# A change to a kernel

A Trainium2 kernel in Tile for eight cores. Each change is traced through the code before it is run; then its result is given, and at the end why.

## The inputs

From the reference program:

~~~python
kernel_name = 'mk_seq_postln_d1_jaxref_r4_7eecaf'
~~~

The reference program's inputs, by name, type and shape, before any split over the cores:

~~~text
L0_attn_x: bfloat16 [16, 512, 256]
L0_attn_qkv_w: bfloat16 [256, 768]
L0_attn_qkv_b: bfloat16 [768]
L0_attn_rq_w: bfloat16 [256, 64]
L0_attn_rq_b: bfloat16 [64]
L0_attn_rkv_w: bfloat16 [256, 128]
L0_attn_rkv_b: bfloat16 [128]
L0_attn_rout_w: bfloat16 [64, 256]
L0_attn_rout_b: bfloat16 [256]
L0_attn_out_w: bfloat16 [256, 256]
L0_attn_out_b: bfloat16 [256]
L0_attn_gl_w: bfloat16 [16, 1]
L0_attn_gr_w: bfloat16 [16, 1]
L0_ffn_w_up: bfloat16 [1024, 256]
L0_ffn_w_down: bfloat16 [256, 1024]
~~~

## The kernel

This version passes the check below.

~~~python
import numpy as np
import ml_dtypes
from concourse import bass, mybir
from concourse.libnrt import ArmIdentity, get_dma_mask_from_physical
from concourse.kernels.custom_comms.operand import DstId, remote_transfer
BF = mybir.dt.bfloat16
F32 = mybir.dt.float32
ACTF = mybir.ActivationFunctionType
OP = mybir.AluOpType
AX = mybir.AxisListType
ENG = mybir.EngineType
FORCE = False
PIECES = [(0, 0, 256), (0, 256, 256)] + [(1, 128 * m, 128) for m in range(4)]
def input_shard_spec():
    return {"L0_attn_x": (("core_a", "core_b", "hbm"), None, None)}
def _consts():
    bf = ml_dtypes.bfloat16
    p = np.arange(128)
    a = p[:, None]
    r = p[None, :]
    c = {}
    c["ident"] = np.eye(128)
    c["pool"] = (a // 8 == np.arange(16)[None, :])
    c["own"] = a < r
    prev = (a >= r) & ~((a == 0) & (r == 0))
    c["prev"] = prev
    c["blk"] = (a // 16 == r // 16)
    tok = np.arange(512)[None, :]
    c["lm"] = ((a % 64) < tok // 8)
    NEG = -1e30
    first = np.concatenate([np.zeros((128, 128), bool), (a < r).T], axis=1)
    rest = np.concatenate([prev.T, (a < r).T], axis=1)
    c["rm"] = np.where(np.concatenate([first, rest, rest, rest], axis=1), 0.0, NEG)
    lr = [np.tile(np.arange(64)[None, :] < (128 * n + a) // 8, (1, 2)) for n in range(4)]
    c["lrm"] = np.where(np.concatenate(lr, axis=1), 0.0, NEG)
    off, arrs, o = {}, [], 0
    for k, v in c.items():
        off[k] = (o, o + v.shape[1])
        o += v.shape[1]
        arrs.append(v.astype(np.float32))
    bfarr = np.concatenate(arrs, axis=1).astype(bf)
    km = (a // 16 == np.arange(8)[None, :]).astype(np.float32)
    sm = np.zeros((128, 4, 20), np.float32)
    sm[0, 0, :16] = 1
    sm[:8, 0, 16:] = 1
    sm = sm.reshape(128, 80)
    misc = np.zeros((128, 8), np.float32)
    misc[:, 0] = -0.5
    misc[:, 1] = 0.5
    misc[:, 2] = 1e-5
    misc[:, 3] = -16.0
    fparr = np.concatenate([km, sm, 1.0 - sm, misc, np.ones((128, 128))], axis=1).astype(np.float32)
    return bfarr, off, fparr
def _target(arm):
    base = arm.logical - arm.logical % 8
    for k in range(8):
        a = ArmIdentity(int(arm) // 8 * 8 + k, n=128)
        if a.logical == base:
            return a
    raise AssertionError
def _arrivals(arm):
    n = 0
    for k in range(8):
        a = int(arm) // 8 * 8 + k
        if a != int(arm):
            n += bin(get_dma_mask_from_physical(a, int(arm))).count("1")
    return n
def _bcast(ap, n, pos):
    l = [list(e) for e in ap.ap]
    l.insert(pos, [0, n])
    return bass.AP(ap.tensor, ap.offset, l)
def kernel(tc, ins, outs):
    nc = tc.nc
    x = ins["L0_attn_x"]
    out = outs[0]
    bfarr, off, fparr = _consts()
    cb_d = nc.inline_tensor(bfarr, name="cbf")
    cf_d = nc.inline_tensor(fparr, name="cfp")
    V, S, G, T = nc.vector, nc.scalar, nc.gpsimd, nc.tensor
    from contextlib import ExitStack
    with ExitStack() as es:
        cpool = es.enter_context(tc.sbuf_pool(name="cst", bufs=1))
        wk = es.enter_context(tc.sbuf_pool(name="wk", bufs=2))
        psS = es.enter_context(tc.psum_pool(name="psS", bufs=2))
        psA = es.enter_context(tc.psum_pool(name="psA", bufs=1))
        psG = es.enter_context(tc.psum_pool(name="psG", bufs=3))
        dpool = es.enter_context(tc.tile_pool(name="land", bufs=1, space=bass.MemoryType.DRAM))
        land = [dpool.tile([8, PIECES[i][2], 256], BF, name=f"ld{i}") for i in range(6)]
        ov = out.rearrange("(r b) s d -> b r s d", b=2)
        def ct(shape, dt, name):
            return cpool.tile(shape, dt, name=name)
        xt = ct([128, 2, 4, 256], BF, "xt")
        cb = ct([128, bfarr.shape[1]], BF, "cb")
        cf = ct([128, fparr.shape[1]], F32, "cf")
        wqkv = ct([128, 2, 768], BF, "wqkv")
        wl = ct([128, 2, 320], BF, "wl")
        brow = ct([8, 128], BF, "brow")
        bvr = ct([128, 320], BF, "bvr")
        wo = ct([128, 2, 256], BF, "wo")
        wr = ct([128, 256], BF, "wr")
        obr = ct([128, 256], BF, "obr")
        wun = ct([128, 2048], BF, "wun")
        wdn = ct([128, 2048], BF, "wdn")
        def W(k, v):
            return cb[:, off[k][0]:off[k][1]]
        zz = ct([128, 640], BF, "zz")
        V.memset(zz[:].bitcast(F32), 0.0)
        V.memset(brow[:], 0.0)
        nc.sync.dma_start(out=xt[:, 0], in_=x[0].rearrange("(m p) d -> p m d", p=128))
        e = off["prev"][0]
        nc.scalar.dma_start(out=cb[:, 0:e], in_=cb_d[:, 0:e])
        wq_v = ins["L0_attn_qkv_w"][:, :].rearrange("(k p) f -> p k f", p=128)
        nc.scalar.dma_start(out=wqkv[:, :, 256:512], in_=wq_v[:, :, 256:512])
        wrm = ct([128, 2], BF, "wrm")
        S.activation(out=wrm[:, 0:1], in_=zz[:, 0:1], func=ACTF.Exp)
        wps = psA.tile([128, 512], F32, name="wps", tag="A")
        for i in range(24):
            T.matmul(wps[:, 0:128], lhsT=zz[:, 0:128], rhs=zz[:, 128:256], start=True, stop=True)
        nc.sync.dma_start(out=brow[0:4, :], in_=ins["L0_attn_qkv_b"][0:512].rearrange("(c p) -> c p", p=128))
        nc.sync.dma_start(out=wqkv[:, :, 0:256], in_=wq_v[:, :, 0:256])
        nc.sync.dma_start(out=cf[:, 0:176], in_=cf_d[:, 0:176])
        nc.sync.dma_start(out=brow[4:5, 0:64], in_=ins["L0_attn_rq_b"][:].unsqueeze(0))
        nc.sync.dma_start(out=brow[5:6, 0:64], in_=ins["L0_attn_rkv_b"][0:64].unsqueeze(0))
        nc.sync.dma_start(out=wqkv[:, :, 512:768], in_=wq_v[:, :, 512:768])
        nc.sync.dma_start(out=bvr[:, 0:256], in_=ins["L0_attn_qkv_b"][512:768].partition_broadcast(128))
        nc.sync.dma_start(out=bvr[:, 256:320], in_=ins["L0_attn_rkv_b"][64:128].partition_broadcast(128))
        rkv_v = ins["L0_attn_rkv_w"][:, :].rearrange("(k p) f -> p k f", p=128)
        G.memset(wl[:, :, 64:256].rearrange("p k (a c) -> p k a c", a=3)[:, :, 0:3:2, :], 0.0)
        nc.gpsimd.dma_start(out=wl[:, :, 0:64], in_=ins["L0_attn_rq_w"][:, :].rearrange("(k p) f -> p k f", p=128))
        nc.gpsimd.dma_start(out=wl[:, :, 128:192], in_=rkv_v[:, :, 0:64])
        nc.gpsimd.dma_start(out=wl[:, :, 256:320], in_=rkv_v[:, :, 64:128])
        nc.sync.dma_start(out=xt[:, 1], in_=x[1].rearrange("(m p) d -> p m d", p=128))
        nc.sync.dma_start(out=wun[:].rearrange("p (t d) -> p t d", t=8), in_=ins["L0_ffn_w_up"][:, :].rearrange("(t p) d -> p t d", p=128))
        nc.sync.dma_start(out=cf[:, 176:], in_=cf_d[:, 176:])
        nc.sync.dma_start(out=wdn[:].rearrange("p (t d) -> p t d", t=2), in_=ins["L0_ffn_w_down"][:, :].rearrange("(t p) d -> p t d", p=128))
        grow = ct([2, 128], BF, "grow")
        for i, nm in ((0, "L0_attn_gl_w"), (1, "L0_attn_gr_w")):
            nc.sync.dma_start(out=grow[i:i + 1, :].rearrange("o (j e) -> o j e", e=16),
                              in_=_bcast(ins[nm][:, :].rearrange("e o -> o e"), 8, 1))
        nc.sync.dma_start(out=wo[:], in_=ins["L0_attn_out_w"][:, :].rearrange("(k p) f -> p k f", p=128))
        nc.sync.dma_start(out=cb[:, e:], in_=cb_d[:, e:])
        ident = W("ident", 0)
        own_m = W("own", 0)
        poolm = W("pool", 0)
        blk = W("blk", 0)
        lm = W("lm", 0)
        km_mask = cf[:, 0:8]
        smask = cf[:, 8:88].rearrange("p (m h) -> p m h", m=4)
        nsmask = cf[:, 88:168].rearrange("p (m h) -> p m h", m=4)
        misc = cf[:, 168:176]
        ones_f = cf[:, 176:304]
        xT = [ct([128, 2, 512], BF, f"xT{b}") for b in range(2)]
        plT = [ct([128, 2, 128], BF, f"plT{b}") for b in range(2)]
        qT = [ct([128, 2, 512], BF, f"qT{b}") for b in range(2)]
        kT = [ct([128, 2, 512], BF, f"kT{b}") for b in range(2)]
        kmk = [[ct([128, 8, 640], BF, f"kmk{b}{t}") for t in range(2)] for b in range(2)]
        vF = [ct([128, 5, 272], BF, f"vF{b}") for b in range(2)]
        rqT = ct([128, 2, 512], BF, "rqT")
        rkT = ct([128, 2, 64], BF, "rkT")
        rkb = ct([128, 2, 2, 128], BF, "rkb")
        rvb = ct([128, 2, 2, 34], BF, "rvb")
        dens = ct([128, 8, 20], F32, "dens")
        lo = ct([128, 8, 384], BF, "lo")
        lT = [ct([128, 3, 512], BF, f"lT{b}") for b in range(2)]
        uT = [ct([128, 2, 512], BF, f"uT{b}") for b in range(2)]
        bc = ct([128, 8], F32, "bc")
        for t in range(2):
            V.tensor_copy(out=kmk[0][t][:, :, 0:128], in_=_bcast(zz[:, 0:128], 8, 1))
        V.tensor_copy(out=kmk[1][0][:], in_=_bcast(zz[:], 8, 1))
        G.memset(rvb[:], 0.0)
        for jj in range(2):
            G.memset(rvb[64 * jj:64 * jj + 64, :, :, 17 * jj + 16:17 * jj + 17], 1.0)
        for b in range(2):
            G.memset(vF[b][:, 1:5, :].rearrange("p m (h e) -> p (m h) e", e=17)[:, :, 16:17], 1.0)
        G.memset(kmk[1][1][:].bitcast(F32), 0.0)
        for b in range(2):
            G.memset(vF[b][:, 0, :], 0.0)
        G.memset(lo[:, :, 320:384], 0.0)
        G.memset(lo[:, :, 320:321], 1.0)
        G.memset(wr[:], 0.0)
        G.memset(obr[:], 0.0)
        nc.sync.dma_start(out=wr[0:64, :], in_=ins["L0_attn_rout_w"][:, :])
        nc.sync.dma_start(out=wr[64:65, :], in_=ins["L0_attn_rout_b"][:].unsqueeze(0))
        nc.sync.dma_start(out=obr[64:65, :], in_=ins["L0_attn_out_b"][:].unsqueeze(0))
        def kmk_dma(b, t, q):
            for j in range(8):
                q[j % len(q)].dma_start(out=kmk[b][t][16 * j:16 * j + 16, j, 128:640], in_=kT[b][16 * j:16 * j + 16, t, :])
        def front(b):
            for k in range(2):
                px = psG.tile([128, 512], BF, name="px", tag="G")
                for m in range(4):
                    T.transpose(px[:, 128 * m:128 * m + 128], xt[:, b, m, 128 * k:128 * k + 128], ident)
                V.tensor_copy(out=xT[b][:, k, :], in_=px[:])
                if b == 1:
                    yield
            if b == 0:
                pb = psG.tile([128, 8], BF, name="pbc", tag="G")
                T.transpose(pb[:], brow[:], ident[0:8, 0:8])
                V.tensor_copy(out=bc[:, 0:6], in_=pb[:, 0:6])
            for t in range(2):
                pk = psG.tile([128, 512], F32, name="pk", tag="G")
                for k in range(2):
                    T.matmul(pk[:], lhsT=wqkv[:, k, 256 + 128 * t:384 + 128 * t], rhs=xT[b][:, k, :], start=k == 0, stop=k == 1)
                if b == 0 and t == 0:
                    S.activation(out=kT[b][:, t, :], in_=pk[:], func=ACTF.Identity, bias=bc[:, 2 + t:3 + t], scale=1.0)
                else:
                    V.tensor_scalar(out=kT[b][:, t, :], in0=pk[:], scalar1=bc[:, 2 + t:3 + t], scalar2=None, op0=OP.add)
                    if b == 1:
                        kmk_dma(b, t, [nc.sync])
                if b == 1:
                    yield
                pq = psG.tile([128, 512], F32, name="pq", tag="G")
                for k in range(2):
                    T.matmul(pq[:], lhsT=wqkv[:, k, 128 * t:128 * t + 128], rhs=xT[b][:, k, :], start=k == 0, stop=k == 1)
                if b == 0:
                    V.tensor_scalar(out=qT[b][:, t, :], in0=pq[:], scalar1=bc[:, t:t + 1], scalar2=None, op0=OP.add)
                    for j in (0, 5, 1, 6, 2, 7, 3, 4):
                        if j >= 5:
                            S.activation(out=kmk[b][t][:, j, 128:640], in_=kT[b][:, t, :], func=ACTF.Copy, scale=km_mask[:, j:j + 1])
                        else:
                            V.tensor_scalar(out=kmk[b][t][:, j, 128:640], in0=kT[b][:, t, :], scalar1=km_mask[:, j:j + 1], scalar2=None, op0=OP.mult)
                else:
                    V.tensor_scalar(out=qT[b][:, t, :], in0=pq[:], scalar1=bc[:, t:t + 1], scalar2=None, op0=OP.add)
                yield
            for m in range(4):
                pv = psG.tile([128, 256], F32, name="pv", tag="G")
                for k in range(2):
                    T.matmul(pv[:], lhsT=xT[b][:, k, 128 * m:128 * m + 128], rhs=wqkv[:, k, 512:768], start=k == 0, stop=k == 1)
                vv = vF[b][:, 1 + m, :].rearrange("p (h e) -> p h e", e=17)[:, :, 0:16]
                V.tensor_tensor(out=vv, in0=pv[:].rearrange("p (h e) -> p h e", e=16), in1=bvr[:, 0:256].rearrange("p (h e) -> p h e", e=16), op=OP.add)
                if m % 2:
                    yield
            pp = psG.tile([128, 2, 64], F32, name="pp", tag="G")
            for k in range(2):
                for m in range(4):
                    T.matmul(pp[:, k, 16 * m:16 * m + 16], lhsT=xt[:, b, m, 128 * k:128 * k + 128], rhs=poolm, start=True, stop=True)
            V.tensor_copy(out=plT[b][:, :, :].rearrange("p k (d l) -> p k d l", d=2), in_=_bcast(pp[:], 2, 2))
            pr = psG.tile([128, 512], F32, name="pr", tag="G")
            for k in range(2):
                T.matmul(pr[:], lhsT=wl[:, k, 0:128], rhs=xT[b][:, k, :], start=k == 0, stop=k == 1)
            V.tensor_scalar(out=rqT[:, b, :], in0=pr[:], scalar1=bc[:, 4:5], scalar2=None, op0=OP.add)
            yield
            prk = psG.tile([128, 128], F32, name="prk", tag="G")
            for k in range(2):
                T.matmul(prk[:, 0:64], lhsT=wl[:, k, 128:256], rhs=plT[b][:, k, 0:64], start=k == 0, stop=k == 1)
            for k in range(2):
                T.matmul(prk[:, 64:128], lhsT=plT[b][:, k, :], rhs=wl[:, k, 256:320], start=k == 0, stop=k == 1)
            V.tensor_scalar(out=rkT[:, b, :], in0=prk[:, 0:64], scalar1=0.125, scalar2=bc[:, 5:6], op0=OP.mult, op1=OP.add)
            for j in range(4):
                V.tensor_scalar(out=rkb[:, b, j // 2, 64 * (j % 2):64 * (j % 2) + 64], in0=rkT[:, b, :], scalar1=km_mask[:, j:j + 1], scalar2=None, op0=OP.mult)
            for jj in range(2):
                V.scalar_tensor_tensor(
                    out=rvb[64 * jj:64 * jj + 64, b, :, 17 * jj:17 * jj + 16],
                    in0=prk[64 * jj:64 * jj + 64, 64:128].rearrange("p (g j e) -> p g j e", j=2, e=16)[:, :, jj, :], scalar=0.125,
                    in1=bvr[64 * jj:64 * jj + 64, 256:320].rearrange("p (g j e) -> p g j e", j=2, e=16)[:, :, jj, :],
                    op0=OP.mult, op1=OP.add)
            yield
        def lat_scores(b):
            pls = []
            for p in range(2):
                pz = psG.tile([128, 512], F32, name="pz", tag="G")
                T.matmul(pz[:], lhsT=rkb[:, b, p, :], rhs=rqT[:, b, :], start=True, stop=True)
                pl = wk.tile([128, 512], BF, name=f"pl{p}")
                S.activation(out=pl[:], in_=pz[:], func=ACTF.Exp, scale=0.25)
                V.tensor_tensor(out=pl[:], in0=pl[:], in1=lm, op=OP.mult)
                pls.append(pl)
            return pls
        def scores(b, n, t, prev):
            ps = psS.tile([128, 1024], F32, name="ps", tag="S")
            c = 128 * n + (0 if prev else 128)
            for j in range(8):
                T.matmul(ps[:, 128 * j:128 * j + 128], lhsT=kmk[b][t][:, j, c:c + 128], rhs=qT[b][:, t, 128 * n:128 * n + 128], start=True, stop=True)
            pt = wk.tile([128, 1024], BF, name="pt", bufs=6)
            S.activation(out=pt[:], in_=ps[:], func=ACTF.Exp, bias=misc[:, 3:4], scale=0.25)
            pm = pt[:].rearrange("p (h r) -> p h r", h=8)
            if not prev and t == 1 and n in (0, 2, 3):
                G.affine_select(out=pm, in_=pm, pattern=[[0, 8], [1, 128]], base=-1, channel_multiplier=-1, compare_op=OP.is_ge, fill=0.0)
            elif prev:
                G.affine_select(out=pm, in_=pm, pattern=[[0, 8], [-128, 128]], base=-1, channel_multiplier=129, compare_op=OP.is_ge, fill=0.0)
            else:
                V.tensor_tensor(out=pm, in0=pm, in1=_bcast(own_m, 8, 1), op=OP.mult)
            return pt
        def av(b, n, t, tiles, pa):
            for j in range(8):
                h = 8 * t + j
                o = pa[:, 17 * h:17 * h + 17]
                if n > 0:
                    T.matmul(o, lhsT=tiles[1][:, 128 * j:128 * j + 128], rhs=vF[b][:, n, 17 * h:17 * h + 17], start=True, stop=False)
                T.matmul(o, lhsT=tiles[0][:, 128 * j:128 * j + 128], rhs=vF[b][:, 1 + n, 17 * h:17 * h + 17], start=n == 0, stop=True)
        def finish_block(b, n, pls, pa):
            for p in range(2):
                T.matmul(pa[:, 272 + 34 * p:306 + 34 * p], lhsT=pls[p][:, 128 * n:128 * n + 128], rhs=rvb[:, b, p, :], start=True, stop=True)
            hp = tc.high_priority(400)
            hp.__enter__()
            pav = pa[:, 0:340].rearrange("p (h e) -> p h e", e=17)
            dn = dens[:, 4 * b + n, :]
            V.tensor_tensor(out=dn, in0=pav[:, :, 16], in1=smask[:, n, :], op=OP.add)
            rc = wk.tile([128, 20], F32, name="rc")
            V.reciprocal(out=rc[:], in_=dn)
            V.tensor_tensor(out=lo[:, 4 * b + n, 0:320].rearrange("p (h e) -> p h e", e=16), in0=pav[:, :, 0:16], in1=_bcast(rc[:], 16, 2), op=OP.mult)
            hp.__exit__(None, None, None)
        def attention(b):
            pls = []
            pend = []
            pas = {}
            def flush():
                n, t, tiles = pend.pop(0)
                if t == 0:
                    pas[n] = psA.tile([128, 512], F32, name="pa", tag="A")
                av(b, n, t, tiles, pas[n])
                if t == 1:
                    finish_block(b, n, pls, pas[n])
            for n in range(4):
                for t in range(2):
                    if (n, t) == (1, 0):
                        pls.extend(lat_scores(b))
                    tiles = [scores(b, n, t, False)]
                    if n > 0:
                        tiles.append(scores(b, n, t, True))
                    pend.append((n, t, tiles))
                    if len(pend) > 2:
                        flush()
                    yield
            flush()
            flush()
            yield
        def flag(bs):
            w = 80 * len(bs)
            d = dens[:, 4 * bs[0]:4 * bs[0] + 4 * len(bs), :].rearrange("p m h -> p (m h)")
            hp = tc.high_priority(400)
            hp.__enter__()
            c1 = wk.tile([128, 160], BF, name="c1")
            V.tensor_scalar(out=c1[:, 0:w], in0=d, scalar1=1e-30, scalar2=None, op0=OP.is_ge)
            c2 = wk.tile([128, 160], BF, name="c2")
            V.scalar_tensor_tensor(out=c2[:, 0:w], in0=d, scalar=1e30, in1=c1[:, 0:w], op0=OP.is_le, op1=OP.mult)
            hp.__exit__(None, None, None)
            return c2, w
        def load_flag(c2, w):
            pf = psA.tile([1, 160], F32, name="pf", tag="A")
            T.matmul(pf[:, 0:w], lhsT=ones_b[:], rhs=c2[:, 0:w], start=True, stop=True)
            fi = wk.tile([1, 1], mybir.dt.int32, name="fi")
            with nc.allow_low_precision("exact count"):
                V.tensor_reduce(out=fi[:], in_=pf[:, 0:w], axis=AX.X, op=OP.add)
            return nc.values_load(fi[0:1, 0:1], min_val=0, max_val=128 * w), 128 * w
        def safe_attention(b):
            rm = W("rm", 0).rearrange("p (n c) -> p n c", n=4)
            lrm = W("lrm", 0).rearrange("p (n c) -> p n c", n=4)
            with tc.For_i(0, 4, 1) as n:
                q0 = bass.ds(n * 128, 128)
                pa = psG.tile([128, 512], F32, name="spa", tag="G")
                for u in range(10):
                    lat = u >= 8
                    t, jp = u // 4, u % 4
                    w = 64 if lat else 256
                    ps = psG.tile([128, 2, w], F32, name="sps", tag="G")
                    if lat:
                        T.matmul(ps[:].rearrange("p a c -> p (a c)"), lhsT=rqT[:, b, q0], rhs=rkb[:, b, u - 8, :], start=True, stop=True)
                        madd = lrm[:, bass.ds(n, 1), :].rearrange("p o (a c) -> p (o a) c", a=2)
                    else:
                        for i in range(2):
                            T.matmul(ps[:, i, :], lhsT=qT[b][:, t, q0], rhs=kmk[b][t][:, 2 * jp + i, bass.ds(n * 128, 256)], start=True, stop=True)
                        madd = _bcast(rm[:, bass.ds(n, 1), :].rearrange("p o c -> p (o c)"), 2, 1)
                    sm = wk.tile([128, 2, w], F32, name=f"sm{w}", bufs=1)
                    V.scalar_tensor_tensor(out=sm[:], in0=ps[:], scalar=0.25, in1=madd, op0=OP.mult, op1=OP.add)
                    mx = wk.tile([128, 2], F32, name="mx", bufs=1)
                    V.tensor_reduce(out=mx[:], in_=sm[:], axis=AX.X, op=OP.max)
                    V.tensor_scalar(out=mx[:], in0=mx[:], scalar1=-1.0, scalar2=None, op0=OP.mult)
                    sp = wk.tile([128, 2, w], BF, name=f"sp{w}", bufs=1)
                    for i in range(2):
                        S.activation(out=sp[:, i, :], in_=sm[:, i, :], func=ACTF.Exp, bias=mx[:, i:i + 1], scale=1.0)
                    nt = w // 64
                    pt = psG.tile([128, 4, 128], BF, name="spt", tag="G")
                    flat = sp[:].rearrange("p a c -> p (a c)")
                    nt = w * 2 // 128
                    for i in range(nt):
                        T.transpose(pt[:, i, :], flat[:, 128 * i:128 * i + 128], ident)
                    st = wk.tile([128, 4, 128], BF, name="sst", bufs=1)
                    V.tensor_copy(out=st[:, 0:nt, :], in_=pt[:, 0:nt, :])
                    if lat:
                        p = u - 8
                        T.matmul(pa[:, 272 + 34 * p:306 + 34 * p], lhsT=st[:, 0, :], rhs=rvb[:, b, p, :], start=True, stop=True)
                    else:
                        for i in range(2):
                            h = 8 * t + 2 * jp + i
                            for k in range(2):
                                T.matmul(pa[:, 17 * h:17 * h + 17], lhsT=st[:, 2 * i + k, :],
                                         rhs=vF[b][:, bass.ds(n + k, 1), 17 * h:17 * h + 17].rearrange("p o e -> p (o e)"), start=k == 0, stop=k == 1)
                pav = pa[:, 0:340].rearrange("p (h e) -> p h e", e=17)
                rc = wk.tile([128, 20], F32, name="src", bufs=1)
                V.reciprocal(out=rc[:], in_=pav[:, :, 16])
                V.tensor_tensor(out=rc[:], in0=rc[:], in1=nsmask[:, bass.ds(n, 1), :].rearrange("p o h -> p (o h)"), op=OP.mult)
                V.tensor_tensor(out=lo[:, bass.ds(n + 4 * b, 1), 0:320].rearrange("p o (h e) -> p (o h) e", e=16), in0=pav[:, :, 0:16], in1=_bcast(rc[:], 16, 2), op=OP.mult)
        def guard(bs, flagged, after=ACTF.Exp):
            r, full = load_flag(*flagged)
            with tc.If(r < (1000000 if FORCE else full), preferred_fallthrough_block=False):
                for b in bs:
                    safe_attention(b)
                if after != ACTF.Exp:
                    S.activation(out=wrm[:, 1:2], in_=zz[:, 0:1], func=after)
        glb = ct([128, 128], BF, "glb")
        grb = ct([128, 128], BF, "grb")
        rwT = ct([128, 2, 128], BF, "rwT")
        RG = ct([128, 256], BF, "RG")
        RW = ct([128, 256], BF, "RW")
        nwr = ct([128, 256], BF, "nwr")
        woh = ct([128, 2, 256], BF, "woh")
        ones_b = ct([128, 1], BF, "onesb")
        V.memset(ones_b[:], 1.0)
        def gate_weights():
            pt_ = psG.tile([128, 260], BF, name="prt", tag="G")
            for t in range(2):
                T.transpose(pt_[:, 128 * t:128 * t + 128], wr[:, 128 * t:128 * t + 128], ident)
            T.transpose(pt_[:, 256:258], grow[:], ident[0:2, 0:2])
            V.tensor_copy(out=rwT[:], in_=pt_[:, 0:256].rearrange("p (t c) -> p t c", t=2))
            V.tensor_copy(out=bc[:, 6:8], in_=pt_[:, 256:258])
            V.tensor_scalar(out=grb[:], in0=blk, scalar1=bc[:, 7:8], scalar2=None, op0=OP.mult)
            V.tensor_scalar(out=glb[:], in0=blk, scalar1=bc[:, 6:7], scalar2=None, op0=OP.mult)
            V.tensor_scalar(out=woh[:], in0=wo[:], scalar1=0.5, scalar2=None, op0=OP.mult)
            V.tensor_scalar(out=nwr[:], in0=wr[:], scalar1=-1.0, scalar2=None, op0=OP.mult)
            yield
            pg = psG.tile([128, 512], F32, name="pg", tag="G")
            for t in range(2):
                T.matmul(pg[:, 128 * t:128 * t + 128], lhsT=rwT[:, t, :], rhs=grb[:], start=True, stop=True)
            V.tensor_copy(out=RG[:], in_=pg[:, 0:256])
            for t in range(2):
                T.matmul(pg[:, 256:512], lhsT=rwT[:, t, :], rhs=wo[:, t, :], start=t == 0, stop=t == 1)
            V.tensor_tensor(out=RW[:], in0=pg[:, 256:512], in1=obr[:], op=OP.add)
            yield
        wuT = ct([128, 2, 1024], BF, "wuT")
        wdT = ct([128, 8, 256], BF, "wdT")
        def ternary(src, which):
            sc = wk.tile([128, 2048], BF, name=f"sc{which}", bufs=1)
            ab = wk.tile([128, 1], F32, name="ab")
            S.activation(out=sc[:], in_=src[:], func=ACTF.Abs, accum_out=ab[:])
            yield
            pb = psG.tile([128, 1], F32, name="pb", tag="G")
            T.matmul(pb[:], lhsT=ones_f, rhs=ab[:], start=True, stop=True)
            th = wk.tile([128, 2], F32, name="th")
            V.tensor_scalar(out=th[:, 0:1], in0=pb[:], scalar1=0.5 / 262144.0, scalar2=None, op0=OP.mult)
            V.tensor_scalar(out=th[:, 1:2], in0=pb[:], scalar1=-0.5 / 262144.0, scalar2=None, op0=OP.mult)
            ng = wk.tile([128, 2048], BF, name=f"ng{which}", bufs=1)
            V.tensor_scalar(out=ng[:], in0=src[:], scalar1=th[:, 1:2], scalar2=None, op0=OP.is_lt)
            yield
            V.tensor_scalar(out=sc[:], in0=src[:], scalar1=th[:, 0:1], scalar2=None, op0=OP.is_gt)
            for c in range(2):
                V.tensor_tensor(out=ng[:, 1024 * c:1024 * c + 1024], in0=sc[:, 1024 * c:1024 * c + 1024], in1=ng[:, 1024 * c:1024 * c + 1024], op=OP.subtract)
            yield
            yield
            for hf in range(2):
                pw = psG.tile([128, 1024], BF, name="pw", tag="G")
                if which == 0:
                    for ft in range(8):
                        T.transpose(pw[:, 128 * ft:128 * ft + 128], ng[:, 256 * ft + 128 * hf:256 * ft + 128 * hf + 128], ident)
                    V.tensor_copy(out=wuT[:, hf, :], in_=pw[:])
                else:
                    for f4 in range(4):
                        ft = 4 * hf + f4
                        for dt in range(2):
                            T.transpose(pw[:, 256 * f4 + 128 * dt:256 * f4 + 128 * dt + 128], ng[:, 1024 * dt + 128 * ft:1024 * dt + 128 * ft + 128], ident)
                    V.tensor_copy(out=wdT[:, 4 * hf:4 * hf + 4, :], in_=pw[:].rearrange("p (f d) -> p f d", f=4))
                yield
        xn = ct([128, 2, 4, 256], BF, "xn")
        xnT = [[ct([128, 2, 256], BF, f"xnT{b}{mp}") for mp in range(2)] for b in range(2)]
        t1s = ct([128, 8], F32, "t1s")
        e2s = ct([128, 8], F32, "e2s")
        def gate(b):
            for n in range(4):
                ptr = psG.tile([128, 384], BF, name="ptr", tag="G")
                for t in range(3):
                    T.transpose(ptr[:, 128 * t:128 * t + 128], lo[:, 4 * b + n, 128 * t:128 * t + 128], ident)
                V.tensor_copy(out=lT[b][:, :, 128 * n:128 * n + 128], in_=ptr[:].rearrange("p (t c) -> p t c", t=3))
                if n % 2:
                    yield
            for t in range(2):
                pz = psG.tile([128, 512], F32, name="pgz", tag="G")
                T.matmul(pz[:], lhsT=glb[:], rhs=lT[b][:, t, :], start=True, stop=False)
                T.matmul(pz[:], lhsT=RG[:, 128 * t:128 * t + 128], rhs=lT[b][:, 2, :], start=False, stop=True)
                th = wk.tile([128, 512], BF, name="gth")
                S.activation(out=th[:], in_=pz[:], func=ACTF.Tanh, scale=0.5)
                pr = psG.tile([128, 512], F32, name="pgr", tag="G")
                T.matmul(pr[:], lhsT=ident, rhs=lT[b][:, t, :], start=True, stop=False)
                T.matmul(pr[:], lhsT=nwr[:, 128 * t:128 * t + 128], rhs=lT[b][:, 2, :], start=False, stop=True)
                V.scalar_tensor_tensor(out=uT[b][:, t, :], in0=th[:], scalar=1.0, in1=pr[:], op0=OP.add, op1=OP.mult)
                yield
        def ln1(b, mp):
            po = psG.tile([128, 2, 256], F32, name="po", tag="G")
            mv = wk.tile([128, 2, 2], F32, name="mv")
            c = slice(4 * b + 2 * mp, 4 * b + 2 * mp + 2)
            for i in range(2):
                m = 2 * mp + i
                sl = slice(128 * m, 128 * m + 128)
                for t in range(2):
                    T.matmul(po[:, i, :], lhsT=uT[b][:, t, sl], rhs=woh[:, t, :], start=t == 0, stop=False)
                T.matmul(po[:, i, :], lhsT=lT[b][:, 2, sl], rhs=RW[:], start=False, stop=False)
                for k in range(2):
                    T.matmul(po[:, i, 128 * k:128 * k + 128], lhsT=xT[b][:, k, sl], rhs=ident, start=False, stop=k == 1)
            for i in range(2):
                st = wk.tile([128, 6], F32, name="st")
                V.bn_stats(out=st[:], in_=po[:, i, :])
                V.bn_aggr(out=mv[:, i, :], in_=st[:])
            vv = wk.tile([128, 2, 2], F32, name="vv")
            V.tensor_tensor(out=vv[:], in0=_bcast(mv[:, :, 1], 2, 2), in1=_bcast(misc[:, 2:6:3], 2, 1), op=OP.add)
            rs = wk.tile([128, 2, 2], F32, name="rs")
            G.tensor_tensor(out=rs[:], in0=vv[:], in1=_bcast(misc[:, 0:2], 2, 1), op=OP.pow)
            t1 = t1s[:, c]
            V.tensor_tensor(out=t1, in0=rs[:, :, 0], in1=rs[:, :, 1], op=OP.mult)
            V.tensor_scalar(out=t1, in0=t1, scalar1=1e-8, scalar2=None, op0=OP.add)
            V.reciprocal(out=t1, in_=t1)
            s2 = wk.tile([128, 2], F32, name="s2")
            V.tensor_tensor(out=s2[:], in0=rs[:, :, 0], in1=t1, op=OP.mult)
            nb = wk.tile([128, 2], F32, name="nb")
            V.scalar_tensor_tensor(out=nb[:, 0:1], in0=mv[:, 0, 0:1], scalar=-1.0, in1=s2[:, 0:1], op0=OP.mult, op1=OP.mult)
            V.scalar_tensor_tensor(out=e2s[:, c], in0=t1, scalar=1e-5, in1=t1, op0=OP.mult, op1=OP.mult)
            S.activation(out=xn[:, b, 2 * mp, :], in_=po[:, 0, :], func=ACTF.Identity, bias=nb[:, 0:1], scale=s2[:, 0:1])
            V.tensor_scalar(out=xn[:, b, 2 * mp + 1, :], in0=po[:, 1, :], scalar1=mv[:, 1, 0:1], scalar2=s2[:, 1:2], op0=OP.subtract, op1=OP.mult)
            yield
        def xnorm_t(b, mp):
            xnp = psG.tile([128, 2, 2, 128], BF, name="xnp", tag="G")
            for i in range(2):
                for k in range(2):
                    T.transpose(xnp[:, k, i, :], xn[:, b, 2 * mp + i, 128 * k:128 * k + 128], ident)
            V.tensor_copy(out=xnT[b][mp][:].rearrange("p k (i c) -> p k i c", i=2), in_=xnp[:])
            yield
        hT = [[[ct([128, 4, 256], BF, f"hT{b}{mp}{q}") for q in range(2)] for mp in range(2)] for b in range(2)]
        h2 = [[[ct([128, 4, 256], BF, f"h2{b}{mp}{q}") for q in range(2)] for mp in range(2)] for b in range(2)]
        om = [ct([128, PIECES[i][2] // 128, 256], BF, f"om{i}") for i in range(6)]
        def up(b, mp):
            for q in range(2):
                ph = psS.tile([128, 4, 256], F32, name="ph", tag="S")
                for i in range(4):
                    ft = 4 * q + i
                    for k in range(2):
                        T.matmul(ph[:, i, :], lhsT=wuT[:, k, 128 * ft:128 * ft + 128], rhs=xnT[b][mp][:, k, :], start=k == 0, stop=k == 1)
                hh = hT[b][mp][q]
                S.activation(out=hh[:], in_=ph[:], func=ACTF.Gelu)
                eng = G if b == 0 and q == 0 else V
                eng.tensor_tensor(out=h2[b][mp][q][:], in0=hh[:], in1=hh[:], op=OP.mult)
                yield
        def down(b, mp):
            c = slice(4 * b + 2 * mp, 4 * b + 2 * mp + 2)
            pss = psA.tile([128, 2], F32, name="pss", tag="A")
            pds = psG.tile([128, 2, 256], F32, name="pds", tag="G")
            ri = wk.tile([128, 2], F32, name="ri")
            mv = wk.tile([128, 2, 2], F32, name="mw")
            y = wk.tile([128, 2, 256], F32, name="y")
            rs = wk.tile([128, 2], F32, name="rt")
            for i in range(2):
                sl = slice(128 * i, 128 * i + 128)
                for ft in range(8):
                    T.matmul(pds[:, i, :], lhsT=hT[b][mp][ft // 4][:, ft % 4, sl], rhs=wdT[:, ft, :], start=ft == 0, stop=ft == 7)
                if i == 0:
                    for mm in range(2):
                        for ft in range(8):
                            T.matmul(pss[:, mm:mm + 1], lhsT=h2[b][mp][ft // 4][:, ft % 4, 128 * mm:128 * mm + 128], rhs=ones_b[:], start=ft == 0, stop=ft == 7)
                    if b == 0:
                        V.tensor_scalar(out=ri[:], in0=pss[:], scalar1=1.0 / 1024.0, scalar2=None, op0=OP.mult)
                        G.tensor_tensor(out=ri[:], in0=ri[:], in1=_bcast(misc[:, 1], 2, 1), op=OP.pow)
                    else:
                        S.activation(out=ri[:], in_=pss[:], func=ACTF.Sqrt, scale=1.0 / 1024.0)
                    V.tensor_scalar(out=ri[:], in0=ri[:], scalar1=1e-8, scalar2=None, op0=OP.add)
                    V.reciprocal(out=ri[:], in_=ri[:])
                    V.tensor_tensor(out=ri[:], in0=ri[:], in1=t1s[:, c], op=OP.mult)
            yield
            for i in range(2):
                m = 2 * mp + i
                V.scalar_tensor_tensor(out=y[:, i, :], in0=pds[:, i, :], scalar=ri[:, i:i + 1], in1=xn[:, b, m, :], op0=OP.mult, op1=OP.add)
                st = wk.tile([128, 6], F32, name="su")
                V.bn_stats(out=st[:], in_=y[:, i, :])
                V.bn_aggr(out=mv[:, i, :], in_=st[:])
                if b == 1:
                    S.activation(out=rs[:, i:i + 1], in_=mv[:, i, 1:2], func=ACTF.Sqrt, bias=e2s[:, 4 * b + m:4 * b + m + 1], scale=1.0)
                    V.reciprocal(out=rs[:, i:i + 1], in_=rs[:, i:i + 1])
                    V.tensor_scalar(out=om[2 + m][:, 0, :], in0=y[:, i, :], scalar1=mv[:, i, 0:1], scalar2=rs[:, i:i + 1], op0=OP.subtract, op1=OP.mult)
            if b == 0:
                vv = wk.tile([128, 2], F32, name="vw")
                V.tensor_tensor(out=vv[:], in0=mv[:, :, 1], in1=e2s[:, c], op=OP.add)
                G.tensor_tensor(out=rs[:], in0=vv[:], in1=_bcast(misc[:, 0], 2, 1), op=OP.pow)
                for i in range(2):
                    V.tensor_scalar(out=om[mp][:, i, :], in0=y[:, i, :], scalar1=mv[:, i, 0:1], scalar2=rs[:, i:i + 1], op0=OP.subtract, op1=OP.mult)
            yield
        def send(cc, ids):
            for arm in tc.SwitchCoreId([ENG.Pool, ENG.SP], n=128):
                me = arm.logical % 8
                if me == 0:
                    if ids[0] == 0:
                        cc.wait_entry_barrier(synchronizes=[l[:] for l in land])
                    for i in ids:
                        cc.wait_inc(cc.sems[i], _arrivals(arm), acquire=[land[i][:]])
                    for i in ids:
                        b, o, w = PIECES[i]
                        nc.sync.dma_start(out=ov[b, 0, o:o + w, :].rearrange("(m p) d -> p m d", p=128), in_=om[i][:])
                        nc.sync.dma_start(out=ov[b, 1:8, o:o + w, :], in_=land[i][1:8])
                else:
                    tgt = _target(arm)
                    mask = get_dma_mask_from_physical(int(arm), int(tgt))
                    for i in ids:
                        cc.remote_dma_fused([remote_transfer(
                            dst_ids=[DstId(tgt.pa.rid, tgt.pa.pnc)], dma_engine_mask=mask,
                            remote_sem=cc.sems[i].sem, src=om[i][:],
                            dst=land[i][me].rearrange("(m p) d -> p m d", p=128))])
        def run(g, k=1000):
            for _ in range(k):
                if next(g, 0) == 0:
                    return
        def chain(*gs):
            for g in gs:
                yield from g
        def gap(k):
            for _ in range(k):
                yield
        def weave(main, fill, k):
            while next(main, 0) != 0:
                run(fill, k)
            run(fill)
        es.enter_context(tc.manual_schedule(engines={ENG.PE}))
        fr0, fr1 = front(0), front(1)
        at0, at1 = attention(0), attention(1)
        t0, t1_ = ternary(wun, 0), ternary(wdn, 1)
        gw = gate_weights()
        run(fr0, 1)
        run(at0, 1)
        run(fr0, 1)
        run(at0, 1)
        run(fr0)
        run(t0, 1)
        run(at0, 1)
        run(fr1, 3)
        run(at0, 1)
        run(t1_, 1)
        run(fr1, 3)
        run(at0, 1)
        run(fr1, 2)
        run(t0, 1)
        run(at0, 1)
        run(fr1)
        run(t0, 1)
        run(gw, 1)
        run(at0, 1)
        run(t1_, 1)
        run(gw)
        run(at0, 1)
        run(t1_, 1)
        run(t0, 3)
        run(at0)
        f0 = flag([0])
        run(at1, 1)
        run(t0)
        run(at1, 1)
        run(t1_, 3)
        guard([0], f0)
        run(at1, 1)
        run(t1_)
        g0 = gate(0)
        run(g0, 1)
        for k in range(3):
            run(at1, 1)
            run(g0, 1)
        run(at1, 1)
        run(ln1(0, 0))
        run(at1, 1)
        run(ln1(0, 1))
        run(at1)
        run(xnorm_t(0, 0))
        run(xnorm_t(0, 1))
        f1 = flag([1])
        with tc.collective(replica_groups=[list(range(8))], shared_outs=[l[:] for l in land], sems=6) as cc:
            u = up(0, 0)
            run(u, 1)
            guard([1], f1, ACTF.Gelu)
            g1 = gate(1)
            run(g1, 2)
            run(u)
            run(g1, 1)
            u = up(0, 1)
            run(u, 1)
            run(g1)
            run(u)
            run(down(0, 0))
            run(ln1(1, 0))
            run(ln1(1, 1))
            run(down(0, 1))
            send(cc, [0, 1])
            for mp in range(2):
                run(xnorm_t(1, mp))
                run(up(1, mp))
            run(down(1, 0))
            run(down(1, 1))
            send(cc, [2, 3, 4, 5])
~~~

## The check

Each version is built for the chip and then run in the instruction-level simulator with its race detector on. The run must end, and the outputs must be finite and agree with the reference within bounds. A version can fail by a data race, a semaphore race, a deadlock, NaN or inf, wrong values, a read of memory that it has not written, or a refusal by the build. The simulator fills memory that was never written with NaN and refuses most reads of bytes that still belong to an earlier tile. Tile gives a tile its slot at its first write; tiles of one tag take their slots in the order in which the code first writes them, while other ready work may be reordered; a deadlock over slots is found when the kernel is built. The race detector takes semaphore waits and drains, with what follows from them, as order. Queue order serves between TensorE's matmuls and transposes, except in the row-tile case below; on another engine it does not order a compute instruction's write after an earlier compute instruction's read, whatever the distance. It also counts as data races, when nothing orders them, two engines on one PSUM bank and 32-partition quadrant, reads included; two matmuls from different row tiles of one tiling mode into one bank and quadrant; and two Pool instructions in which different Q7 cores both read or both write the same 16 partitions, the cores being counted from each operand's start partition. A wait on an engine's compute instruction covers its earlier compute instructions. Most reads of SBUF or PSUM bytes last written under another tensor's name are refused, padding included.

## Change 1, to the kernel above

~~~diff
--- before.py
+++ after.py
@@ -185,61 +185,56 @@
         def kmk_dma(b, t, q):
             for j in range(8):
                 q[j % len(q)].dma_start(out=kmk[b][t][16 * j:16 * j + 16, j, 128:640], in_=kT[b][16 * j:16 * j + 16, t, :])
-        def front(b):
+        def f_x(b):
             for k in range(2):
                 px = psG.tile([128, 512], BF, name="px", tag="G")
                 for m in range(4):
                     T.transpose(px[:, 128 * m:128 * m + 128], xt[:, b, m, 128 * k:128 * k + 128], ident)
                 V.tensor_copy(out=xT[b][:, k, :], in_=px[:])
-                if b == 1:
-                    yield
-            if b == 0:
-                pb = psG.tile([128, 8], BF, name="pbc", tag="G")
-                T.transpose(pb[:], brow[:], ident[0:8, 0:8])
-                V.tensor_copy(out=bc[:, 0:6], in_=pb[:, 0:6])
-            for t in range(2):
-                pk = psG.tile([128, 512], F32, name="pk", tag="G")
-                for k in range(2):
-                    T.matmul(pk[:], lhsT=wqkv[:, k, 256 + 128 * t:384 + 128 * t], rhs=xT[b][:, k, :], start=k == 0, stop=k == 1)
-                if b == 0 and t == 0:
-                    S.activation(out=kT[b][:, t, :], in_=pk[:], func=ACTF.Identity, bias=bc[:, 2 + t:3 + t], scale=1.0)
+        def f_bias():
+            pb = psG.tile([128, 8], BF, name="pbc", tag="G")
+            T.transpose(pb[:], brow[:], ident[0:8, 0:8])
+            V.tensor_copy(out=bc[:, 0:6], in_=pb[:, 0:6])
+        def f_k(b, t, eng):
+            pk = psG.tile([128, 512], F32, name="pk", tag="G")
+            for k in range(2):
+                T.matmul(pk[:], lhsT=wqkv[:, k, 256 + 128 * t:384 + 128 * t], rhs=xT[b][:, k, :], start=k == 0, stop=k == 1)
+            if eng is S:
+                S.activation(out=kT[b][:, t, :], in_=pk[:], func=ACTF.Identity, bias=bc[:, 2 + t:3 + t], scale=1.0)
+            else:
+                V.tensor_scalar(out=kT[b][:, t, :], in0=pk[:], scalar1=bc[:, 2 + t:3 + t], scalar2=None, op0=OP.add)
+            if b == 1:
+                kmk_dma(b, t, [nc.sync])
+        def f_q(b, t):
+            pq = psG.tile([128, 512], F32, name="pq", tag="G")
+            for k in range(2):
+                T.matmul(pq[:], lhsT=wqkv[:, k, 128 * t:128 * t + 128], rhs=xT[b][:, k, :], start=k == 0, stop=k == 1)
+            V.tensor_scalar(out=qT[b][:, t, :], in0=pq[:], scalar1=bc[:, t:t + 1], scalar2=None, op0=OP.add)
+        def f_mask(b, t):
+            for j in (0, 5, 1, 6, 2, 7, 3, 4):
+                if j >= 5:
+                    S.activation(out=kmk[b][t][:, j, 128:640], in_=kT[b][:, t, :], func=ACTF.Copy, scale=km_mask[:, j:j + 1])
                 else:
-                    V.tensor_scalar(out=kT[b][:, t, :], in0=pk[:], scalar1=bc[:, 2 + t:3 + t], scalar2=None, op0=OP.add)
-                    if b == 1:
-                        kmk_dma(b, t, [nc.sync])
-                if b == 1:
-                    yield
-                pq = psG.tile([128, 512], F32, name="pq", tag="G")
-                for k in range(2):
-                    T.matmul(pq[:], lhsT=wqkv[:, k, 128 * t:128 * t + 128], rhs=xT[b][:, k, :], start=k == 0, stop=k == 1)
-                if b == 0:
-                    V.tensor_scalar(out=qT[b][:, t, :], in0=pq[:], scalar1=bc[:, t:t + 1], scalar2=None, op0=OP.add)
-                    for j in (0, 5, 1, 6, 2, 7, 3, 4):
-                        if j >= 5:
-                            S.activation(out=kmk[b][t][:, j, 128:640], in_=kT[b][:, t, :], func=ACTF.Copy, scale=km_mask[:, j:j + 1])
-                        else:
-                            V.tensor_scalar(out=kmk[b][t][:, j, 128:640], in0=kT[b][:, t, :], scalar1=km_mask[:, j:j + 1], scalar2=None, op0=OP.mult)
-                else:
-                    V.tensor_scalar(out=qT[b][:, t, :], in0=pq[:], scalar1=bc[:, t:t + 1], scalar2=None, op0=OP.add)
-                yield
-            for m in range(4):
+                    V.tensor_scalar(out=kmk[b][t][:, j, 128:640], in0=kT[b][:, t, :], scalar1=km_mask[:, j:j + 1], scalar2=None, op0=OP.mult)
+        def f_v(b, ms):
+            for m in ms:
                 pv = psG.tile([128, 256], F32, name="pv", tag="G")
                 for k in range(2):
                     T.matmul(pv[:], lhsT=xT[b][:, k, 128 * m:128 * m + 128], rhs=wqkv[:, k, 512:768], start=k == 0, stop=k == 1)
                 vv = vF[b][:, 1 + m, :].rearrange("p (h e) -> p h e", e=17)[:, :, 0:16]
                 V.tensor_tensor(out=vv, in0=pv[:].rearrange("p (h e) -> p h e", e=16), in1=bvr[:, 0:256].rearrange("p (h e) -> p h e", e=16), op=OP.add)
-                if m % 2:
-                    yield
+        def f_pool(b):
             pp = psG.tile([128, 2, 64], F32, name="pp", tag="G")
             for k in range(2):
                 for m in range(4):
                     T.matmul(pp[:, k, 16 * m:16 * m + 16], lhsT=xt[:, b, m, 128 * k:128 * k + 128], rhs=poolm, start=True, stop=True)
-            V.tensor_copy(out=plT[b][:, :, :].rearrange("p k (d l) -> p k d l", d=2), in_=_bcast(pp[:], 2, 2))
+            V.tensor_copy(out=plT[b][:].rearrange("p k (d l) -> p k d l", d=2), in_=_bcast(pp[:], 2, 2))
+        def f_rq(b):
             pr = psG.tile([128, 512], F32, name="pr", tag="G")
             for k in range(2):
                 T.matmul(pr[:], lhsT=wl[:, k, 0:128], rhs=xT[b][:, k, :], start=k == 0, stop=k == 1)
             V.tensor_scalar(out=rqT[:, b, :], in0=pr[:], scalar1=bc[:, 4:5], scalar2=None, op0=OP.add)
-            yield
+        def f_rk(b):
             prk = psG.tile([128, 128], F32, name="prk", tag="G")
             for k in range(2):
                 T.matmul(prk[:, 0:64], lhsT=wl[:, k, 128:256], rhs=plT[b][:, k, 0:64], start=k == 0, stop=k == 1)
@@ -254,7 +249,6 @@
                     in0=prk[64 * jj:64 * jj + 64, 64:128].rearrange("p (g j e) -> p g j e", j=2, e=16)[:, :, jj, :], scalar=0.125,
                     in1=bvr[64 * jj:64 * jj + 64, 256:320].rearrange("p (g j e) -> p g j e", j=2, e=16)[:, :, jj, :],
                     op0=OP.mult, op1=OP.add)
-            yield
         def lat_scores(b):
             pls = []
             for p in range(2):
@@ -299,31 +293,23 @@
             V.reciprocal(out=rc[:], in_=dn)
             V.tensor_tensor(out=lo[:, 4 * b + n, 0:320].rearrange("p (h e) -> p h e", e=16), in0=pav[:, :, 0:16], in1=_bcast(rc[:], 16, 2), op=OP.mult)
             hp.__exit__(None, None, None)
-        def attention(b):
-            pls = []
-            pend = []
-            pas = {}
-            def flush():
-                n, t, tiles = pend.pop(0)
-                if t == 0:
-                    pas[n] = psA.tile([128, 512], F32, name="pa", tag="A")
-                av(b, n, t, tiles, pas[n])
-                if t == 1:
-                    finish_block(b, n, pls, pas[n])
-            for n in range(4):
-                for t in range(2):
-                    if (n, t) == (1, 0):
-                        pls.extend(lat_scores(b))
-                    tiles = [scores(b, n, t, False)]
-                    if n > 0:
-                        tiles.append(scores(b, n, t, True))
-                    pend.append((n, t, tiles))
-                    if len(pend) > 2:
-                        flush()
-                    yield
-            flush()
-            flush()
-            yield
+        pls = {}
+        pend = []
+        pas = {}
+        def flush():
+            b, n, t, tiles = pend.pop(0)
+            if t == 0:
+                pas[b, n] = psA.tile([128, 512], F32, name="pa", tag="A")
+            av(b, n, t, tiles, pas[b, n])
+            if t == 1:
+                finish_block(b, n, pls[b], pas[b, n])
+        def step(b, n, t):
+            tiles = [scores(b, n, t, False)]
+            if n > 0:
+                tiles.append(scores(b, n, t, True))
+            pend.append((b, n, t, tiles))
+            if len(pend) > 2:
+                flush()
         def flag(bs):
             w = 80 * len(bs)
             d = dens[:, 4 * bs[0]:4 * bs[0] + 4 * len(bs), :].rearrange("p m h -> p (m h)")
@@ -336,7 +322,7 @@
             hp.__exit__(None, None, None)
             return c2, w
         def load_flag(c2, w):
-            pf = psA.tile([1, 160], F32, name="pf", tag="A")
+            pf = psG.tile([1, 160], F32, name="pf", tag="G")
             T.matmul(pf[:, 0:w], lhsT=ones_b[:], rhs=c2[:, 0:w], start=True, stop=True)
             fi = wk.tile([1, 1], mybir.dt.int32, name="fi")
             with nc.allow_low_precision("exact count"):
@@ -483,6 +469,8 @@
                 V.scalar_tensor_tensor(out=uT[b][:, t, :], in0=th[:], scalar=1.0, in1=pr[:], op0=OP.add, op1=OP.mult)
                 yield
         def ln1(b, mp):
+            hp = tc.high_priority(300)
+            hp.__enter__()
             po = psG.tile([128, 2, 256], F32, name="po", tag="G")
             mv = wk.tile([128, 2, 2], F32, name="mv")
             c = slice(4 * b + 2 * mp, 4 * b + 2 * mp + 2)
@@ -513,6 +501,7 @@
             V.scalar_tensor_tensor(out=e2s[:, c], in0=t1, scalar=1e-5, in1=t1, op0=OP.mult, op1=OP.mult)
             S.activation(out=xn[:, b, 2 * mp, :], in_=po[:, 0, :], func=ACTF.Identity, bias=nb[:, 0:1], scale=s2[:, 0:1])
             V.tensor_scalar(out=xn[:, b, 2 * mp + 1, :], in0=po[:, 1, :], scalar1=mv[:, 1, 0:1], scalar2=s2[:, 1:2], op0=OP.subtract, op1=OP.mult)
+            hp.__exit__(None, None, None)
             yield
         def xnorm_t(b, mp):
             xnp = psG.tile([128, 2, 2, 128], BF, name="xnp", tag="G")
@@ -612,56 +601,72 @@
             while next(main, 0) != 0:
                 run(fill, k)
             run(fill)
-        es.enter_context(tc.manual_schedule(engines={ENG.PE}))
-        fr0, fr1 = front(0), front(1)
-        at0, at1 = attention(0), attention(1)
+        es.enter_context(tc.manual_schedule(engines={ENG.PE, ENG.Activation}))
         t0, t1_ = ternary(wun, 0), ternary(wdn, 1)
         gw = gate_weights()
-        run(fr0, 1)
-        run(at0, 1)
-        run(fr0, 1)
-        run(at0, 1)
-        run(fr0)
+        f_x(0)
+        f_bias()
+        f_k(0, 0, S)
+        f_q(0, 0)
+        f_mask(0, 0)
+        f_k(0, 1, V)
+        f_q(0, 1)
+        step(0, 0, 0)
+        f_mask(0, 1)
+        f_v(0, range(4))
+        f_pool(0)
+        step(0, 0, 1)
+        f_rq(0)
+        f_rk(0)
+        step(0, 1, 0)
+        f_x(1)
+        pls[0] = lat_scores(0)
+        step(0, 1, 1)
+        f_k(1, 0, V)
+        f_k(1, 1, V)
         run(t0, 1)
-        run(at0, 1)
-        run(fr1, 3)
-        run(at0, 1)
+        step(0, 2, 0)
+        f_q(1, 0)
+        f_q(1, 1)
+        step(0, 2, 1)
+        f_v(1, range(2))
+        f_pool(1)
+        run(t0, 1)
+        step(0, 3, 0)
+        f_v(1, range(2, 4))
+        f_rq(1)
+        f_rk(1)
+        run(t0, 1)
         run(t1_, 1)
-        run(fr1, 3)
-        run(at0, 1)
-        run(fr1, 2)
-        run(t0, 1)
-        run(at0, 1)
-        run(fr1)
-        run(t0, 1)
+        step(0, 3, 1)
         run(gw, 1)
-        run(at0, 1)
+        run(t1_, 1)
+        step(1, 0, 0)
         run(t1_, 1)
         run(gw)
-        run(at0, 1)
-        run(t1_, 1)
         run(t0, 3)
-        run(at0)
+        step(1, 0, 1)
+        pls[1] = lat_scores(1)
+        run(t0)
         f0 = flag([0])
-        run(at1, 1)
-        run(t0)
-        run(at1, 1)
+        step(1, 1, 0)
         run(t1_, 3)
         guard([0], f0)
-        run(at1, 1)
+        step(1, 1, 1)
         run(t1_)
         g0 = gate(0)
+        run(g0, 2)
+        step(1, 2, 0)
         run(g0, 1)
-        for k in range(3):
-            run(at1, 1)
-            run(g0, 1)
-        run(at1, 1)
+        step(1, 2, 1)
+        run(g0)
+        step(1, 3, 0)
         run(ln1(0, 0))
-        run(at1, 1)
+        step(1, 3, 1)
         run(ln1(0, 1))
-        run(at1)
+        flush()
         run(xnorm_t(0, 0))
-        run(xnorm_t(0, 1))
+        flush()
         f1 = flag([1])
         with tc.collective(replica_groups=[list(range(8))], shared_outs=[l[:] for l in land], sems=6) as cc:
             u = up(0, 0)
@@ -670,16 +675,18 @@
             g1 = gate(1)
             run(g1, 2)
             run(u)
+            run(xnorm_t(0, 1))
             run(g1, 1)
             u = up(0, 1)
             run(u, 1)
             run(g1)
             run(u)
-            run(down(0, 0))
             run(ln1(1, 0))
             run(ln1(1, 1))
+            run(down(0, 0))
+            send(cc, [0])
             run(down(0, 1))
-            send(cc, [0, 1])
+            send(cc, [1])
             for mp in range(2):
                 run(xnorm_t(1, mp))
                 run(up(1, mp))
~~~

### Trace

1. Hunks, in order.
   - `front` becomes `f_x`, `f_bias`, `f_k`, `f_q`, `f_mask`, `f_v`, `f_pool`, `f_rq` and `f_rk`. These touch xT, bc, kT, qT, kmk, vF, plT, rqT, rkb, rvb and tag G.
   - `attention` becomes `step` and `flush`, with `pls`, `pend` and `pas` shared across both batches (tags S and A, `pt`).
   - `pf` moves from tag A to tag G.
   - `ln1` is wrapped in `high_priority(300)`.
   - The manual schedule gains the Activation engine, and the main sequence is reordered.
   - `xnorm_t(0, 1)` moves into the collective, `ln1(1, *)` moves before `down(0, 0)`, and the first send splits into `[0]` and `[1]`.

2. Front pieces: does every read have an earlier write? For b=0 the order is `f_x`, `f_bias`, `f_k(0,0)`, `f_q(0,0)`, `f_mask(0,0)`, `f_k(0,1)`, `f_q(0,1)`, `step(0,0,0)`, `f_mask(0,1)`, `f_v`, `f_pool`, `step(0,0,1)`, `f_rq`, `f_rk`. `step(0,0,0)` reads kmk[0][0] and qT[0][:,0], both written. `step(0,0,1)` reads kmk[0][1], which `f_mask(0,1)` wrote over all eight j. For b=1, `f_x(1)` precedes `f_k(1,*)`, which issue the eight DMAs each through `if b == 1: kmk_dma(...)`. `f_q(1,*)`, `f_v(1,range(2))`, `f_pool(1)`, `f_v(1,range(2,4))`, `f_rq(1)` and `f_rk(1)` all come before `step(1,0,0)`. `f_pool` reads only xt and poolm, so its place before `f_rq` is harmless. plT is written before `f_rk` reads it. Each piece appears once per (b, t), `f_mask` for b=0 only, and m covers 0 to 3.

3. Does `flush` find its latent tiles?
   - The count in `pend` is 1 after (0,0,0), 2 after (0,0,1), and 3 after (0,1,0), which flushes (0,0,0) with t=0 and so needs no pls.
   - `pls[0] = lat_scores(0)` follows; then `step(0,1,1)` flushes (0,0,1) and calls `finish_block(0,0,pls[0],...)`. The key exists.
   - In the middle, `step(1,0,0)` flushes (0,3,0), and `step(1,0,1)` flushes (0,3,1) with pls[0]. `pls[1]` is then built.
   - `step(1,1,0)` flushes (1,0,0), and `step(1,1,1)` flushes (1,0,1) with pls[1].
   - At the end, `step(1,3,1)` flushes (1,2,1), and the two bare `flush()` calls take (1,3,0) and (1,3,1), emptying the list.

   The tags pl0 and pl1 have two slots each and two tiles each over the kernel. No KeyError and no missing block.

4. Slots of `pt`, bufs=6. The worst moment is a step's two new tiles beside two pending entries of two each: 4 + 2 = 6. Across the batch boundary it is (0,3,0) with 2, (0,3,1) with 2, and (1,0,0) with 1, giving 5. The oldest entry was flushed earlier in code, so the seventh tile's slot is freed by earlier PE reads.

5. Tag A has one slot. `pa` is opened by a t=0 flush and closed by the next t=1 flush. Which A tile could be first written between? After `step(1,1,0)`, pa(1,0) is open, and `guard([0], f0)` comes before `step(1,1,1)`. A `pf` on tag A would wait on a release later in PE order. The changed line is `pf = psG.tile([1, 160], F32, name="pf", tag="G")`, so it does not ask for A. `pss` in `down` appears only after the last flush. The open pa is untouched by `safe_attention`, whose PSUM tiles are all tag G.

6. Tag G has three slots. Inside the guard, `spa` stays live while `sps` and then `spt` come and go: three at most. Is any G tile live when the guard begins? Before it, `run(t1_,3)` does ternary steps 4, 5 and 6, whose `pw` is copied out within the step. `pf` is read by `tensor_reduce` before the If. Elsewhere, `gate` holds pgz and pgr, `down` holds pds, and `ln1` holds po, each read in the code before another tile run needs the slot. PSUM sum: S is 2×2 banks, A is 1, G is 3, making 8.

7. Can Activation in code order form a cycle with PE in code order? Every ACT instruction depends on instructions earlier in code: `f_mask`'s Copies on kT, Exp on `ps`, Tanh on `pgz`, the Identity in `ln1` on nb and s2. Steps 3 to 6 show each tile's slot freed by readers that precede its first write. The whole code order is therefore itself a feasible order, and two queues that both follow it cannot oppose each other. DVE and Pool remain free to be placed around it.

8. `high_priority(300)` in `ln1`: can it pull work over a slot? Its matmuls and the Identity sit on manually ordered engines. The DVE and Pool tiles (`mv`, `vv`, `rs`, `s2`, `nb`, `t1`, `st`) have their own tags, first written in code order, with readers inside the same call. The enter and exit bracket the body before `yield`, and `run` advances through them. Data edges still hold.

9. Ternary and gate trips. t0 runs 1, 1, 1, 3 and then to the end, giving all six steps before `up`. t1_ runs 1, 1, 1, 3 and the end, before `down`. gw runs 1 and then finishes before `gate(0)`. g0 runs 2 (all four n), 1, and the rest; uT[0] is complete before `ln1(0, 0)`. `flag([0])` follows the flush of (0,3,1) inside `step(1,0,1)`, so dens rows 0 to 3 are written. `flag([1])` follows the second bare flush.

10. Collective part. `up(0,1)` reads xnT[0][1], which `run(xnorm_t(0, 1))` writes just before. `ln1(1, *)` comes after g1 finishes, so uT[1] and lT[1] exist. It writes t1s and e2s columns 4 to 7, while `down(0, *)` reads columns 0 to 3.

11. Split sends. `send(cc, [0])` needs om[0], written by `down(0,0)` as `om[mp]` with mp=0. On core 0, ids[0] is 0, so the entry barrier runs with all of land. Then `wait_inc` on sems[0] waits for `_arrivals`, and each other core raises sems[0] once. `send(cc, [1])` uses sems[1] and on core 0 skips the `wait_entry_barrier` call, exactly one such call as before. Could core 0's wait stall a peer? The peers' branch contains no wait on core 0's later work, so Pool on core 0 resumes once they send. No semaphore is shared by two pieces. How the barrier signals is not printed, but its single call keeps its place in the first send.

12. Engine legality: Pool gets no PSUM operand (Pool's `pow` reads SBUF `ri`, `vv` and misc). `pf` is written by TensorE and read by VectorE, which the Trainium skill's PSUM page permits. A `[1,160]` fp32 tile fits one bank.

13. Weighing: the riskiest new access is the guard taken while pa(1,0) holds the only A slot, closed by `pf` being on tag G. The strict ACT order closes by step 7. No fault stands; the forecast is a pass, with the remaining doubt on scheduling of ACT around the If blocks.

Verdict before the run: it passes the check (chance of passing: 84 in 100).

### Result

The version passed the check.

## Why change 1 passed

A near version deadlocked:

~~~text
concourse.bass_interp.DeadlockException: Deadlock detected!
Tile pf_915 (needed by I-916, InstMatmult from kernel.py::326) is waiting for a slot of tag 'A' of pool 'psA' (bufs=1); all of that tag's slots are held by pa_886.
If the tiles on a line above must be live at the same time, raise bufs= for their tag or give some of them another tag.
Core 0, ins I-918, InstTensorReduce from kernel.py::329 deadlocked waiting for instruction I-916, InstMatmult from kernel.py::326 to complete in instruction I-918
Core 0, ins I-920, InstTensorLoad from kernel.py::330 deadlocked waiting for instruction I-918, InstTensorReduce from kernel.py::329 to complete in instruction I-920
[cut]
~~~

From that version to this one:

~~~diff
--- before.py
+++ after.py
@@ -323,5 +323,5 @@
             return c2, w
         def load_flag(c2, w):
-            pf = psA.tile([1, 160], F32, name="pf", tag="A")
+            pf = psG.tile([1, 160], F32, name="pf", tag="G")
             T.matmul(pf[:, 0:w], lhsT=ones_b[:], rhs=c2[:, 0:w], start=True, stop=True)
             fi = wk.tile([1, 1], mybir.dt.int32, name="fi")
~~~

The place where it could most easily have broken is `guard([0], f0)`. `step(1, 1, 0)` precedes it and brings the shared `pend` to three entries, so `flush` takes (1,0,0) and opens `pas[1, 0]` on tag A, which has one slot (`bufs=1`). That tile's last matmuls and its readers come with (1,0,1), flushed in `step(1, 1, 1)`, after the guard. TensorE is in `tc.manual_schedule`, so those matmuls queue behind the guard's `pf` matmul.

The line that keeps it right is `pf = psG.tile([1, 160], F32, name="pf", tag="G")`. Tag G has three slots, and each tile before the guard is read out earlier in the code. `safe_attention` uses only tag G too.

The near version kept `pf` on A. Its message says `pf_915`, needed by InstMatmult I-916, waits for a slot of tag 'A' held by `pa_886`; the message gives no batch or block, but by the code `pas[1, 0]` is the only `pa` open at a guard. The reduce I-918 and the load I-920 wait behind it.

In the original kernel `pf` on A was safe: only two `at1` steps precede the guard, so nothing of batch 1 was flushed, and `run(at0)` had emptied batch 0. The deciding rule, one slot per live tile with TensorE in code order, comes from the code and the message.

On a chip. No chip run of this version is shown, and a pass in the simulator leaves that open.

The trace in hindsight. Step 5 decided it: pa(1,0) is open at the guard and `pf` no longer asks for A.

Step 8 is false in listing `t1` among tiles that "have their own tags" with "readers inside the same call": `t1 = t1s[:, c]` is a slice of a constant tile that `down` reads later.

Step 11 is false in "`wait_inc` on sems[0] waits for `_arrivals`" and in "Pool on core 0 resumes once they send": `wait_inc` executes nothing by default, and the later reads of `land[i]` wait. Its "raises sems[0] once" is not the announced count, which sums the mask bits in `_arrivals`.

Step 7's "Steps 3 to 6 show each tile's slot freed" overstates: they cover pl0, pl1, `pt`, A and G; tag S gets only a bank count.

The pass settles the doubt about Activation order around the If blocks in the simulator.

To carry over. When a reordering carries a software pipeline across a guard, list which single-slot PSUM tiles are open there, and check that no matmul in the guard needs that tag while the closing matmuls stand later in a manually ordered TensorE queue.
